# A change to a kernel

A Trainium2 kernel in raw Bass. Each change is traced through the code before it is run; then its result is given, and at the end why.

## The inputs

The reference program's inputs, by name, type and shape:

~~~text
dense_ctx: float32 [512, 16]
ids: int32 [512, 40]
tbl_0: float32 [1000, 64]
tbl_1: float32 [1000, 64]
tbl_2: float32 [1250, 64]
tbl_3: float32 [1000, 64]
tbl_4: float32 [1000, 64]
tbl_5: float32 [125000, 64]
tbl_6: float32 [12500, 64]
tbl_7: float32 [1000, 64]
tbl_8: float32 [12500, 64]
tbl_9: float32 [125000, 64]
tbl_10: float32 [125000, 64]
tbl_11: float32 [12500, 64]
tbl_12: float32 [1000, 64]
tbl_13: float32 [1000, 64]
tbl_14: float32 [1250, 64]
tbl_15: float32 [1250, 64]
tbl_16: float32 [12500, 64]
tbl_17: float32 [1000, 64]
tbl_18: float32 [12500, 64]
tbl_19: float32 [12500, 64]
tbl_20: float32 [1250, 64]
tbl_21: float32 [1000, 64]
tbl_22: float32 [1000, 64]
tbl_23: float32 [1000, 64]
tbl_24: float32 [12500, 64]
tbl_25: float32 [1250, 64]
tbl_26: float32 [1000, 64]
tbl_27: float32 [1250, 64]
tbl_28: float32 [1000, 64]
tbl_29: float32 [1000, 64]
tbl_30: float32 [1000, 64]
tbl_31: float32 [1000, 64]
tbl_32: float32 [1000, 64]
tbl_33: float32 [1000, 64]
tbl_34: float32 [1250, 64]
tbl_35: float32 [1250, 64]
tbl_36: float32 [1000, 64]
tbl_37: float32 [1000, 64]
tbl_38: float32 [12500, 64]
tbl_39: float32 [1000, 64]
W_top1: float32 [796, 512]
b_top1: float32 [512]
W_top2: float32 [512, 256]
b_top2: float32 [256]
W_top3: float32 [256, 1]
L0_rec_W: float32 [780, 64, 64]
~~~

## The kernel

This version passes the check below.

~~~python
from contextlib import ExitStack
import numpy as np
import concourse.bass as bass
from concourse import mybir
ALU = mybir.AluOpType
ACT = mybir.ActivationFunctionType
F32 = mybir.dt.float32
I32 = mybir.dt.int32
P = 128
B = 512
BT = B // P
F = 40
D = 64
NP = F // 2
N_DENSE = 16
N1, N2 = 512, 256
M1, M2 = N1 // P, N2 // P
ONE_HOT_PAIRS = (0, 2, 4, 6)
ONE_HOT_FIELDS = (0, 1, 3, 4, 7, 12, 13, 17)
TABLE_ROWS = 1000
TK = 8
KEPT = ((1, 3, 5, 7), (8, 9, 10, 11))
KEPT_PAIRS = KEPT[0] + KEPT[1]
ROWS_FROM = (8, 16)
ROW_PROD_SLOTS = (4, 2)
ROW_W_SLOTS = 2
ROW_SUMS = 16
ROW_EVERY = 2.0
CHUNK = 8
W_SLOTS = 4
Y_SLOTS = 3
G_UNITS = 8
ROW_SLOTS = 4
ROUND = 4
ROW_LAG = 2
BANK_ROUNDS = 8
SUM_LAG = 3
MIX_SLOTS = 2
LEAD = 5
EARLY_JOBS = {0: [("look", 0), ("look", 2), ("turn", 1)], 3: [("look", 4), ("turn", 3)], 11: [("turn", 5)],
              16: [("look", 6)]}
EARLY_PAIRS = 7
TK_STEP = 2
TK_STEPS = TK // TK_STEP
ROWS_AT = {0: [(n, i) for n in range(2) for i in range(TK_STEPS)] + [(2, 0), (2, 1)], 1: [(2, 2)], 2: [(2, 3)],
           4: [(3, 0)], 7: [(3, 1)], 10: [(3, 2)], 13: [(3, 3)]}
PARTIAL_PAIRS = 2
PARTIAL_EVERY = 4
SPACER = 128
PACED_FROM = 12
def plan_order():
    one_hot, others = list(ONE_HOT_FIELDS), [f for f in range(F) if f not in ONE_HOT_FIELDS]
    return [(one_hot if p // 2 in ONE_HOT_PAIRS else others).pop(0) for p in range(F)]
ORDER = plan_order()
GATHERED = [k for k in range(NP) if k not in ONE_HOT_PAIRS]
def plan_units():
    units = []
    for k in range(1, NP):
        own = [("cross", m, k) for m in range(k) if not any(k >= ROWS_FROM[q] and m in KEPT[q] for q in range(2))]
        if k % 4 == 3:
            own.insert(min(k, 6), ("inner", k // 4))
        units += own
    start = units.index(("cross", 0, ROWS_FROM[0]))
    behind = [[] for _ in units]
    for i in range(BT * (NP - ROWS_FROM[0])):
        k, bt = ROWS_FROM[0] + i // BT, i % BT
        behind[max(start + int(ROW_EVERY * i), units.index(("cross", 0, k)) + 2 * bt)].append(("rows", k, bt, 0))
    for k in range(ROWS_FROM[1], NP):
        for bt in range(BT):
            behind[units.index(("cross", 0, k)) + 2 * bt + 1].append(("rows", k, bt, 1))
    units = [u for unit, more in zip(units, behind) for u in [unit] + more]
    return units, {k: units.index(("cross", 0, k)) for k in range(1, NP)}
UNITS, FIRST = plan_units()
STEPS = len(UNITS)
SUMMED = [s for s, u in enumerate(UNITS) if u[0] != "rows"]
ROWED, ROWED_POOL = ([s for s, u in enumerate(UNITS) if u[0] == "rows" and u[3] == q] for q in range(2))
NUMBER = {s: n for units in (SUMMED, ROWED, ROWED_POOL) for n, s in enumerate(units)}
CHUNKS = -(-len(SUMMED) // CHUNK)
ROUNDS = -(-len(SUMMED) // ROUND)
EARLY_BANKS = 2 * PARTIAL_PAIRS
ROW_BANKS = (EARLY_BANKS - 1, EARLY_BANKS + 1)
BANKS = EARLY_BANKS + 3
ROW_GROUPS = NP - ROWS_FROM[0]
GROUPS_IN_BANK = P // ROW_SUMS
LAST_UNITS = len(SUMMED) - ROUND * (ROUNDS - 1)
DENSE_ROW = 16
Z_TURN_AT = ROWED[BT * GROUPS_IN_BANK - 1] + 8
assert STEPS == 195 and ROUNDS == EARLY_BANKS * BANK_ROUNDS + 1 and LAST_UNITS == ROUND - 1
assert ROW_SUMS * (NP - ROWS_FROM[0] + NP - ROWS_FROM[1]) == 2 * P
INNER_AT = {u[1]: s for s, u in enumerate(UNITS) if u[0] == "inner"}
def pairs_of(s):
    unit = UNITS[s]
    if unit[0] == "cross":
        _, m, k = unit
        return [(h, h, hh, 2 * m + h, 2 * k + hh) for h in range(2) for hh in range(2)]
    a = 4 * unit[1]
    return [(n % 2, n // 2, n % 2 ^ n // 2, 2 * (a + n) + n % 2, 2 * (a + n) + 1 - n % 2) for n in range(4)]
def w_columns(s, bank, half):
    at = bank if UNITS[s][0] == "inner" else half
    return slice(D * at, D * at + D)
def bank_of_round(r):
    return (0, 1, 2, EARLY_BANKS, BANKS - 1)[r // BANK_ROUNDS]
def z_row(s, bank, half):
    r, u = divmod(NUMBER[s], ROUND)
    return bank_of_round(r), 32 * u + 4 * (r % BANK_ROUNDS) + 2 * bank + half
def row_pairs(k, q):
    return [(h, 2 * n + hh, 2 * k + h, 2 * m + hh) for h in range(2) for n, m in enumerate(KEPT[q]) for hh in range(2)]
def row_sum(k, q, h, n):
    return ROW_SUMS * (k - ROWS_FROM[q] + ROW_GROUPS * q) + ROW_SUMS // 2 * h + n
ROW_UNITS = [(k, q) for q in range(2) for k in range(ROWS_FROM[q], NP)]
def plan_jobs():
    jobs_at = [[] for _ in range(STEPS)]
    for at, jobs in EARLY_JOBS.items():
        jobs_at[at] += jobs
    for k in range(EARLY_PAIRS, NP):
        jobs_at[FIRST[k] - LEAD].append(("turn", k))
    for q, s in INNER_AT.items():
        jobs_at[max(FIRST[4 * q + 3], s - 6)].append(("mix", q))
    for pair in range(PARTIAL_PAIRS):
        at = SUMMED[ROUND * BANK_ROUNDS * (2 + pair) - 1] + SUM_LAG + 3
        if pair == 1:
            at = max(at, Z_TURN_AT + 4)
        for m in range(M1):
            while any(job[0] == "turn" for jobs in jobs_at[at - PARTIAL_EVERY + 1:at + PARTIAL_EVERY] for job in jobs):
                at += 1
            jobs_at[at].append(("partial", pair, m))
            at += PARTIAL_EVERY
    jobs_at[Z_TURN_AT].append(("z_turn", 0))
    jobs_at[STEPS - 2].append(("z_turn", 1))
    return jobs_at
JOBS_AT = plan_jobs()
JOBS = [job for at in JOBS_AT for job in at]
TURNS = [job for job in JOBS if job[0] != "mix"]
TURN_SEQ = {job: n for n, job in enumerate(TURNS)}
EARLY_TURNS = sum(job[0] != "mix" for job in JOBS_AT[0])
TURN_BANK = [2 * Y_SLOTS - n if n < EARLY_TURNS else 2 * Y_SLOTS for n in range(len(TURNS))]
ON_DVE = [job[0] == "partial" and job[1] > 0 for job in TURNS]
LOOKS = [job[1] for job in TURNS if job[0] == "look"]
def plan_row_groups():
    at = []
    for k, q in ROW_UNITS:
        j, units = k - ROWS_FROM[q], (ROWED, ROWED_POOL)[q]
        free = units[BT * (j - ROW_W_SLOTS + 1) - 1] if j >= ROW_W_SLOTS else FIRST[EARLY_PAIRS - 1 if q == 0 else ROWS_FROM[1] - 2]
        at.append(max(c for c in range(CHUNKS) if c < W_SLOTS or SUMMED[CHUNK * (c - W_SLOTS + 1) - 1] <= free))
    return at
ROW_GROUP_AT = plan_row_groups()
assert LOOKS == list(ONE_HOT_PAIRS)
def round_at(s):
    last = s - SUM_LAG
    if last >= 0 and UNITS[last][0] != "rows" and NUMBER[last] % ROUND == ROUND - 1:
        return NUMBER[last] // ROUND
    return None
def last_of_round(r):
    return SUMMED[min(ROUND * r + ROUND, len(SUMMED)) - 1]
def dlrm_tower(nc, ids, ids_one_hot, row_numbers, small_tables, tables, dense_t, w_units, w_rows, w1, b1, w2, b2, w3, out):
    ctx = ExitStack()
    with ctx:
        def sb(name, shape, dt=F32):
            return ctx.enter_context(nc.sbuf_tensor(name, shape, dt))
        def ps(name, shape):
            return ctx.enter_context(nc.psum_tensor(name, shape, F32))
        def sem(name):
            return ctx.enter_context(nc.semaphore(name))
        ids_sb = sb("ids_sb", [P, BT, F], I32)
        ident = sb("ident", [P, P])
        selector = sb("selector", [P, 62])
        rows = sb("rows", [P, ROW_SLOTS, BT, 2 * D])
        kept = sb("kept", [P, 2, BT, 4, 2 * D])
        x = sb("x", [P, NP, B])
        numbers = sb("numbers", [P, TK])
        w_sb = sb("w_sb", [P, W_SLOTS, CHUNK * P])
        prod = sb("prod", [P, 2 * G_UNITS, B])
        z_sb = sb("z_sb", [P, BANKS, B])
        w3_sb = sb("w3_sb", [P, M2])
        b1_sb = sb("b1_sb", [P, M1])
        b2_sb = sb("b2_sb", [P, M2])
        x_mix = sb("x_mix", [P, MIX_SLOTS, 2, B])
        spacer = sb("spacer", [P, SPACER])
        with nc.sbuf_tensor("one_hot", [P, 2, TK, B], F32) as one_hot, \
                nc.sbuf_tensor("table", [P, len(LOOKS), 2, TK, D], F32) as table:
            pass
        row_prod = [sb("row_prod", [P, ROW_PROD_SLOTS[0], 2, B]), sb("row_prod_pool", [P, ROW_PROD_SLOTS[1], 2, B])]
        w_rows_sb = sb("w_rows_sb", [P, 2, ROW_W_SLOTS, B])
        z_rows = sb("z_rows", [P, BT, 2 * P])
        w1_sb = sb("w1_sb", [P, BANKS, N1])
        w2_sb = sb("w2_sb", [P, M1, N2])
        partial_sb = sb("partial_sb", [P, M1 - 1, B])
        partial = [partial_sb[:, m, :] for m in range(M1 - 1)] + [z_sb[:, 0, :]]
        ids_all = x[:, NP - 2 * len(LOOKS):NP, :].bitcast(I32)
        h1_sb = prod[:, 0:M1, :]
        h2_sb = prod[:, M1:M1 + M2, :]
        y_sb = prod[0:1, M1 + M2, :]
        y_ps = ps("y_ps", [P, Y_SLOTS, 2, B])
        z_ps = ps("z_ps", [P, B])
        t_ps = ps("t_ps", [P, B])[:]
        def turn_ps(n):
            bank = TURN_BANK[n]
            return t_ps if bank == 2 * Y_SLOTS else y_ps[:, bank // 2, bank % 2, :]
        h1_ps = [y_ps[:, m // 2, m % 2, :] for m in range(M1)]
        h2_ps = [y_ps[:, 2, m, :] for m in range(M2)]
        out_ps = t_ps[0:1, :]
        ids_loaded = sem("ids_loaded")
        gathered = [sem(f"gathered{s}") for s in range(len(KEPT_PAIRS) + ROW_SLOTS)]
        w_rows_loaded = [[sem(f"w_rows_loaded{q}_{s}") for s in range(ROW_W_SLOTS)] for q in range(2)]
        w_loaded = [sem(f"w_loaded{s}") for s in range(W_SLOTS)]
        table_loaded = [sem(f"table_loaded{n}") for n in range(len(LOOKS))]
        looked_loaded = [sem(f"looked_loaded{n}") for n in range(len(LOOKS))]
        numbers_loaded = sem("numbers_loaded")
        w1_loaded = sem("w1_loaded")
        mlp_loaded = sem("mlp_loaded")
        dense_loaded = sem("dense_loaded")
        ident_zeroed = sem("ident_zeroed")
        ident_ready = sem("ident_ready")
        spaced = sem("spaced")
        selector_zeroed = sem("selector_zeroed")
        selector_ready = sem("selector_ready")
        z_zeroed = sem("z_zeroed")
        one_hot_made = sem("one_hot_made")
        one_hot_used = sem("one_hot_used")
        turned = sem("turned")
        turn_on_act = sem("turn_on_act")
        turn_on_dve = sem("turn_on_dve")
        mixed = sem("mixed")
        y_ready = sem("y_ready")
        prod_ready = sem("prod_ready")
        round_summed = sem("round_summed")
        rows_summed = sem("rows_summed")
        rows_halved = sem("rows_halved")
        rows_by_pool = sem("rows_by_pool")
        z_saved = sem("z_saved")
        h1_summed = sem("h1_summed")
        h1_added = sem("h1_added")
        h1_ready = sem("h1_ready")
        h2_summed = sem("h2_summed")
        h2_ready = sem("h2_ready")
        out_summed = sem("out_summed")
        out_ready = sem("out_ready")
        out_stored = sem("out_stored")
        def rows_of(n):
            kept_pairs = len(KEPT_PAIRS)
            if n < kept_pairs:
                return n, 1
            return kept_pairs + (n - kept_pairs) % ROW_SLOTS, (n - kept_pairs) // ROW_SLOTS + 1
        def rows_ap(n, bt):
            place, _ = rows_of(n)
            if n < len(KEPT_PAIRS):
                return kept[:, place // 4, bt, place % 4, :]
            return rows[:, place - len(KEPT_PAIRS), bt, :]
        def wait_turn_done(eng, n):
            if ON_DVE[n]:
                eng.wait_ge(turn_on_dve, sum(ON_DVE[:n + 1]))
            else:
                eng.wait_ge(turn_on_act, n + 1 - sum(ON_DVE[:n + 1]))
        def wait_x(eng, k):
            wait_turn_done(eng, TURN_SEQ["look" if k in ONE_HOT_PAIRS else "turn", k])
        block = ctx.enter_context(nc.Block())
        @block.sync
        def _(sp):
            def load_weights(c):
                if c >= W_SLOTS:
                    sp.wait_ge(y_ready, SUMMED[CHUNK * (c - W_SLOTS + 1) - 1] + 1)
                sp.dma_start(w_sb[:, c % W_SLOTS, :], w_units[c]).then_inc(w_loaded[c % W_SLOTS], 16)
            def load_row_weights(n):
                k, q = ROW_UNITS[n]
                j, units = k - ROWS_FROM[q], (ROWED, ROWED_POOL)[q]
                if j >= ROW_W_SLOTS:
                    sp.wait_ge(y_ready, units[BT * (j - ROW_W_SLOTS + 1) - 1] + 1)
                else:
                    sp.wait_ge(turned, TURN_SEQ["look", LOOKS[-1]] + 1)
                sp.dma_start(w_rows_sb[:, q, j % ROW_W_SLOTS, :],
                             w_rows[n]).then_inc(w_rows_loaded[q][j % ROW_W_SLOTS], 16)
            def load_ids(n):
                for h in range(2):
                    sp.dma_start(ids_all[:, 2 * n + h, :], ids_one_hot[2 * n + h:2 * n + h + 1, :].to_broadcast([P, B])
                                 ).then_inc(looked_loaded[n], 16)
            def load_tables(n):
                for h in range(2):
                    sp.dma_start(table[:, n, h, :, :], small_tables[2 * n + h]).then_inc(table_loaded[n], 16)
            sp.dma_start(numbers[:], row_numbers).then_inc(numbers_loaded, 16)
            load_ids(0)
            sp.dma_start(ids_sb[:], ids.rearrange("(t p) f -> p t f", p=P)).then_inc(ids_loaded, 16)
            load_tables(0)
            load_ids(1)
            load_tables(1)
            load_weights(0)
            for n in range(2, len(LOOKS)):
                load_ids(n)
                load_tables(n)
            for c in range(1, CHUNKS):
                load_weights(c)
                for n in range(len(ROW_UNITS)):
                    if ROW_GROUP_AT[n] == c:
                        load_row_weights(n)
                if c == 5:
                    sp.wait_ge(z_zeroed, 1)
                    sp.dma_start(z_sb[DENSE_ROW:DENSE_ROW + N_DENSE, BANKS - 1, :],
                                 dense_t).then_inc(dense_loaded, 16)
                if c == 9:
                    sp.dma_start(w1_sb[:], w1).then_inc(w1_loaded, 16)
                if c == 11:
                    sp.dma_start(w2_sb[:], w2).then_inc(mlp_loaded, 16)
                    sp.dma_start(w3_sb[:], w3).then_inc(mlp_loaded, 16)
                    sp.dma_start(b1_sb[:], b1).then_inc(mlp_loaded, 16)
                    sp.dma_start(b2_sb[:], b2).then_inc(mlp_loaded, 16)
            sp.wait_ge(out_ready, 1)
            sp.dma_start(out.rearrange("b o -> o b"), y_sb).then_inc(out_stored, 16)
            sp.wait_ge(out_stored, 16)
        @block.gpsimd
        def _(pool):
            pool.memset(ident[:], 0.0).then_inc(ident_zeroed, 1)
            pool.wait_ge(ident_zeroed, 1)
            pool.affine_select(out=ident[:], in_=ident[:], compare_op=ALU.not_equal, fill=1.0, base=0,
                               pattern=[[-1, P]], channel_multiplier=1).then_inc(ident_ready, 1)
            def sum_rows(s):
                _, k, bt, q = UNITS[s]
                n, first = NUMBER[s], row_sum(k, q, 0, 0)
                prods = row_prod[1][:, n % ROW_PROD_SLOTS[1]].rearrange("p h (n e) -> p (h n) e", e=D)
                pool.wait_ge(prod_ready, s + 1)
                for level in range(5):
                    half = D >> level + 1
                    pool.tensor_tensor(prods[:, :, 0:half], prods[:, :, 0:half], prods[:, :, half:2 * half],
                                       ALU.add).then_inc(rows_halved, 1)
                    pool.wait_ge(rows_halved, 5 * n + level + 1)
                pool.tensor_tensor(z_rows[:, bt, first:first + ROW_SUMS], prods[:, :, 0], prods[:, :, 1],
                                   ALU.add).then_inc(rows_by_pool, 1)
            pool.wait_ge(ids_loaded, 16)
            summed = 0
            for n, k in enumerate(GATHERED):
                place, use = rows_of(n)
                if use > 1:
                    pool.wait_ge(turned, TURN_SEQ["turn", GATHERED[n - ROW_SLOTS]] + 1)
                for i in range(2 * BT):
                    h, bt = divmod(i, BT)
                    f = ORDER[2 * k + h]
                    if (at := 2 * BT * n + i) > 0:
                        pool.memset(spacer[:], 0.0).then_inc(spaced, 1)
                        pool.wait_ge(spaced, at)
                    if k >= PACED_FROM:
                        pace = FIRST[k - 2] + i * (FIRST[k - 1] - FIRST[k - 2]) // (2 * BT)
                        while summed < len(ROWED_POOL) and ROWED_POOL[summed] + 3 <= pace:
                            sum_rows(ROWED_POOL[summed])
                            summed += 1
                        pool.wait_ge(y_ready, pace)
                    pool.indirect_dma_start(
                        rows_ap(n, bt)[:, h * D:(h + 1) * D], None, tables[f],
                        bass.IndirectOffsetOnAxis(ap=ids_sb[:, bt, f:f + 1], axis=0),
                    ).then_inc(gathered[place], 16)
            for s in ROWED_POOL[summed:]:
                sum_rows(s)
        @block.scalar
        def _(act):
            def copy_turn(job):
                n = TURN_SEQ[job]
                if job[0] == "partial" and job[1]:
                    return
                act.wait_ge(turned, n + 1)
                if job[0] in ("look", "turn"):
                    act.activation(x[:, job[1], :], turn_ps(n), ACT.Copy).then_inc(turn_on_act, 1)
                elif job[0] == "z_turn":
                    act.activation(z_sb[:, ROW_BANKS[job[1]], :], turn_ps(n), ACT.Copy).then_inc(turn_on_act, 1)
                else:
                    act.activation(partial[job[2]], turn_ps(n), ACT.Copy).then_inc(turn_on_act, 1)
            def mix(q):
                if q >= MIX_SLOTS:
                    act.wait_ge(prod_ready, INNER_AT[q - MIX_SLOTS] + 1)
                for n in range(4):
                    k, into, other = 4 * q + n, D * (n % 2 ^ n // 2), D * (1 - n % 2)
                    wait_x(act, k)
                    act.activation(x_mix[into:into + D, q % MIX_SLOTS, n // 2, :], x[other:other + D, k, :],
                                   ACT.Copy).then_inc(mixed, 1)
            def save_bank(r):
                act.wait_ge(round_summed, r + 1)
                act.activation(z_sb[:, bank_of_round(r), :], z_ps[:], ACT.Copy).then_inc(z_saved, 1)
            def sum_rows(s):
                _, k, bt, q = UNITS[s]
                act.wait_ge(prod_ready, s + 1)
                for h in range(2):
                    for n in range(ROW_SUMS // 2):
                        own = row_prod[0][:, NUMBER[s] % ROW_PROD_SLOTS[0], h, D * n:D * n + D]
                        column = row_sum(k, q, h, n)
                        ins = act.activation(own, own, ACT.Copy, accum_out=z_rows[:, bt, column:column + 1])
                ins.then_inc(rows_summed, 1)
            for s in range(STEPS):
                for job in JOBS_AT[s]:
                    if job[0] == "mix":
                        mix(job[1])
                    else:
                        copy_turn(job)
                if (r := round_at(s)) is not None and r % BANK_ROUNDS == BANK_ROUNDS - 1:
                    save_bank(r)
                if s - ROW_LAG in ROWED:
                    sum_rows(s - ROW_LAG)
            save_bank(ROUNDS - 1)
            act.wait_ge(mlp_loaded, 64)
            for m in range(M1):
                act.wait_ge(h1_added, m + 1)
                act.activation(h1_sb[:, m, :], partial[m], ACT.Relu, bias=b1_sb[:, m:m + 1]).then_inc(h1_ready, 1)
            for m in range(M2):
                act.wait_ge(h2_summed, m + 1)
                act.activation(h2_sb[:, m, :], h2_ps[m], ACT.Relu, bias=b2_sb[:, m:m + 1]).then_inc(h2_ready, 1)
            act.wait_ge(out_summed, 1)
            act.activation(y_sb, out_ps, ACT.Copy).then_inc(out_ready, 1)
        @block.vector
        def _(dve):
            dve.memset(selector[:], 0.0).then_inc(selector_zeroed, 1)
            dve.memset(z_sb[:, BANKS - 1, :], 0.0).then_inc(z_zeroed, 1)
            dve.wait_ge(selector_zeroed, 1)
            for n in range(2):
                dve.memset(selector[D * n:D * n + D, 30 + n:31 + n], 1.0).then_inc(selector_ready, 1)
            def make_rows(n, step):
                if n == 0 and step == 0:
                    dve.wait_ge(numbers_loaded, 16)
                if step == 0:
                    dve.wait_ge(looked_loaded[n], 32)
                if n > 0 and step < TK_STEPS - 1:
                    dve.wait_ge(one_hot_used, (TK_STEPS - 1) * (n - 1) + step + 1)
                elif n > 0:
                    dve.wait_ge(turned, TURN_SEQ["look", LOOKS[n - 1]] + 1)
                for k in range(TK_STEP * step, TK_STEP * step + TK_STEP):
                    for h in range(2):
                        ins = dve.tensor_scalar(one_hot[:, h, k, :], ids_all[:, 2 * n + h, :],
                                                numbers[:, k:k + 1], None, ALU.is_equal)
                ins.then_inc(one_hot_made, 1)
            def add_partial(job):
                n = TURN_SEQ[job]
                dve.wait_ge(turned, n + 1)
                dve.tensor_tensor(partial[job[2]], turn_ps(n), partial[job[2]], ALU.add).then_inc(turn_on_dve, 1)
            def multiply(s):
                unit, n = UNITS[s], NUMBER[s]
                if unit[0] == "rows":
                    q = unit[3]
                    if n >= ROW_PROD_SLOTS[q]:
                        dve.wait_ge((rows_summed, rows_by_pool)[q], n - ROW_PROD_SLOTS[q] + 1)
                    if n == 0:
                        for place in range(4 * q, 4 * q + 4):
                            dve.wait_ge(gathered[place], 16 * 2 * BT)
                    leaf = kept[:, q, unit[2]:unit[2] + 1, :, :].rearrange("p o n d -> p o (n d)")
                    dve.wait_ge(y_ready, s + 1)
                    dve.tensor_tensor(row_prod[q][:, n % ROW_PROD_SLOTS[q]], y_ps[:, s % Y_SLOTS],
                                      leaf.to_broadcast([P, 2, B]), ALU.mult).then_inc(prod_ready, 1)
                    return
                if n >= G_UNITS:
                    dve.wait_ge(round_summed, (n - G_UNITS) // ROUND + 1)
                if unit[0] == "cross":
                    if unit[1] == 0:
                        wait_x(dve, unit[2])
                    leaf = x[:, unit[2]:unit[2] + 1, :].to_broadcast([P, 2, B])
                else:
                    dve.wait_ge(mixed, 4 * unit[1] + 4)
                    leaf = x_mix[:, unit[1] % MIX_SLOTS, :, :]
                at = 2 * (n % G_UNITS)
                dve.wait_ge(y_ready, s + 1)
                dve.tensor_tensor(prod[:, at:at + 2, :], y_ps[:, s % Y_SLOTS], leaf, ALU.mult).then_inc(prod_ready, 1)
            for s in range(STEPS):
                for n, step in ROWS_AT.get(s, ()):
                    make_rows(n, step)
                for job in JOBS_AT[s]:
                    if job[0] == "partial" and job[1]:
                        add_partial(job)
                multiply(s)
            for m in range(M1):
                dve.wait_ge(h1_summed, m + 1)
                dve.tensor_tensor(partial[m], h1_ps[m], partial[m], ALU.add).then_inc(h1_added, 1)
        @block.tensor
        def _(pe):
            def look_up(pair, dst):
                n = LOOKS.index(pair)
                pe.wait_ge(table_loaded[n], 32)
                for k in range(TK):
                    if k % TK_STEP == 0:
                        pe.wait_ge(one_hot_made, TK_STEPS * n + k // TK_STEP + 1)
                    for h in range(2):
                        ins = pe.matmul(dst[D * h:D * h + D, :], table[:, n, h, k, :], one_hot[:, h, k, :],
                                        start=(k == 0), stop=(k == TK - 1))
                    if k == TK - 1:
                        ins.then_inc(turned, 1)
                    elif k % TK_STEP == TK_STEP - 1:
                        ins.then_inc(one_hot_used, 1)
            def turn(job):
                n = TURN_SEQ[job]
                dst = turn_ps(n)
                if TURN_BANK[n] in TURN_BANK[:n]:
                    wait_turn_done(pe, max(i for i in range(n) if TURN_BANK[i] == TURN_BANK[n]))
                if job[0] == "look":
                    look_up(job[1], dst)
                elif job[0] == "turn":
                    at = GATHERED.index(job[1])
                    place, use = rows_of(at)
                    pe.wait_ge(gathered[place], 16 * 2 * BT * use)
                    for bt in range(BT):
                        ins = pe.transpose(dst[:, P * bt:P * bt + P], rows_ap(at, bt), ident[:])
                    ins.then_inc(turned, 1)
                elif job[0] == "z_turn":
                    own = slice(P * job[1], P * job[1] + P)
                    pe.wait_ge(rows_summed, BT * (ROW_GROUPS if job[1] else GROUPS_IN_BANK))
                    if job[1]:
                        pe.wait_ge(rows_by_pool, len(ROWED_POOL))
                    for bt in range(BT):
                        ins = pe.transpose(dst[:, P * bt:P * bt + P], z_rows[:, bt, own], ident[:])
                    ins.then_inc(turned, 1)
                else:
                    _, pair, m = job
                    if m == 0:
                        if pair == 0:
                            pe.wait_ge(w1_loaded, 16)
                        pe.wait_ge(z_saved, 2 + pair)
                        if pair == 1:
                            wait_turn_done(pe, TURN_SEQ["z_turn", 0])
                    for b in (2 * pair, 2 * pair + 1):
                        ins = pe.matmul(dst, w1_sb[:, b, P * m:P * m + P], z_sb[:, b, :],
                                        start=(b % 2 == 0), stop=(b % 2 == 1))
                    ins.then_inc(turned, 1)
            def multiply(s):
                unit, c = UNITS[s], NUMBER[s] // CHUNK
                if unit[0] == "rows":
                    if unit[2] == 0:
                        j, q = unit[1] - ROWS_FROM[unit[3]], unit[3]
                        pe.wait_ge(w_rows_loaded[q][j % ROW_W_SLOTS], 16 * (j // ROW_W_SLOTS + 1))
                elif NUMBER[s] % CHUNK == 0:
                    pe.wait_ge(w_loaded[c % W_SLOTS], 16 * (c // W_SLOTS + 1))
                if s >= Y_SLOTS:
                    pe.wait_ge(prod_ready, s - Y_SLOTS + 1)
                elif any(bank // 2 == s for bank in TURN_BANK[:EARLY_TURNS]):
                    wait_turn_done(pe, max(n for n in range(EARLY_TURNS) if TURN_BANK[n] // 2 == s))
                at, slot = P * (NUMBER[s] % CHUNK), s % Y_SLOTS
                low, high = slice(0, D), slice(D, P)
                if unit[0] == "rows":
                    _, k, bt, q = unit
                    for h, own in enumerate((low, high)):
                        ins = pe.matmul(y_ps[:, slot, h, :], x[own, k, P * bt:P * bt + P],
                                        w_rows_sb[own, q, (k - ROWS_FROM[q]) % ROW_W_SLOTS, :], start=True, stop=True)
                    ins.then_inc(y_ready, 1)
                    return
                if unit[0] == "cross":
                    _, m, k = unit
                    if m == 0:
                        wait_x(pe, k)
                    if k == 1:
                        wait_x(pe, 0)
                    for h, own in enumerate((low, high)):
                        ins = pe.matmul(y_ps[:, slot, h, :], w_sb[own, c % W_SLOTS, at:at + P], x[own, m, :],
                                        start=True, stop=True)
                    ins.then_inc(y_ready, 1)
                    return
                for bank in range(2):
                    for h, own in enumerate((low, high)):
                        ins = pe.matmul(y_ps[(low, high)[h ^ bank], slot, bank, :],
                                        w_sb[own, c % W_SLOTS, at + D * bank:at + D * bank + D],
                                        x[own, 4 * unit[1] + 2 * bank + h, :], start=True, stop=True)
                ins.then_inc(y_ready, 1)
            def sum_round(r):
                units = range(ROUND * r, min(ROUND * r + ROUND, len(SUMMED)))
                pe.wait_ge(prod_ready, last_of_round(r) + 1)
                if r == 0:
                    pe.wait_ge(selector_ready, 2)
                elif r % BANK_ROUNDS == 0:
                    pe.wait_ge(z_saved, r // BANK_ROUNDS)
                row = 4 * (r % BANK_ROUNDS)
                for n in range(2):
                    for u in units:
                        last = n == 1 and (r % BANK_ROUNDS == BANK_ROUNDS - 1 or u + ROUND >= len(SUMMED))
                        q = 32 * (u % ROUND)
                        ins = pe.matmul(z_ps[q:q + 32, :], selector[:, 30 - row - 2 * n:62 - row - 2 * n],
                                        prod[:, 2 * (u % G_UNITS) + n, :],
                                        start=(n == 0 and row == 0), stop=last)
                if r == ROUNDS - 1:
                    pe.wait_ge(dense_loaded, 16)
                    ins = pe.matmul(z_ps[32 * LAST_UNITS:32 * LAST_UNITS + 32, :], ident[:, 0:32], z_sb[:, BANKS - 1, :],
                                    start=True, stop=True)
                ins.then_inc(round_summed, 1)
            def first_layer(b, m):
                if m == 0 and b == ROW_BANKS[1]:
                    wait_turn_done(pe, TURN_SEQ["z_turn", 1])
                elif m == 0:
                    pe.wait_ge(z_saved, 4 if b == EARLY_BANKS else 5)
                return pe.matmul(h1_ps[m], w1_sb[:, b, P * m:P * m + P], z_sb[:, b, :],
                                 start=(b == EARLY_BANKS), stop=(b == BANKS - 1))
            pe.wait_ge(ident_ready, 1)
            for s in range(STEPS):
                for job in JOBS_AT[s]:
                    if job[0] != "mix":
                        turn(job)
                multiply(s)
                if (r := round_at(s)) is not None:
                    sum_round(r)
            for r in range(ROUNDS - 1):
                if last_of_round(r) + SUM_LAG >= STEPS:
                    sum_round(r)
            assert STEPS % Y_SLOTS == 0
            pe.wait_ge(prod_ready, STEPS - 2)
            for m in range(2):
                first_layer(EARLY_BANKS, m)
            sum_round(ROUNDS - 1)
            pe.wait_ge(prod_ready, STEPS)
            for b in range(EARLY_BANKS, BANKS):
                for m in range(2 if b == EARLY_BANKS else 0, M1):
                    ins = first_layer(b, m)
                    if b == BANKS - 1:
                        ins.then_inc(h1_summed, 1)
            pe.wait_ge(mlp_loaded, 64)
            for k in range(M1):
                pe.wait_ge(h1_ready, k + 1)
                for m in range(M2):
                    ins = pe.matmul(h2_ps[m], w2_sb[:, k, P * m:P * m + P], h1_sb[:, k, :],
                                    start=(k == 0), stop=(k == M1 - 1))
                    if k == M1 - 1:
                        ins.then_inc(h2_summed, 1)
            for k in range(M2):
                pe.wait_ge(h2_ready, k + 1)
                ins = pe.matmul(out_ps, w3_sb[:, k:k + 1], h2_sb[:, k, :], start=(k == 0), stop=(k == M2 - 1))
            ins.then_inc(out_summed, 1)
def pair_numbers():
    return {p: n for n, p in enumerate(zip(*np.triu_indices(F, k=1)))}
def lay_out_units(w):
    number = pair_numbers()
    laid = np.zeros((CHUNKS, P, CHUNK, P), w.dtype)
    for s in SUMMED:
        c, at = divmod(NUMBER[s], CHUNK)
        for rows, bank, half, i, j in pairs_of(s):
            i, j = ORDER[i], ORDER[j]
            m = w[number[(i, j)]] if i < j else w[number[(j, i)]].T
            laid[c, D * rows:D * rows + D, at, w_columns(s, bank, half)] = m
    return laid.reshape(CHUNKS, P, CHUNK * P)
def lay_out_rows(w):
    number = pair_numbers()
    laid = np.zeros((len(ROW_UNITS), P, B), w.dtype)
    for at, (k, q) in enumerate(ROW_UNITS):
        for h, n, i, j in row_pairs(k, q):
            i, j = ORDER[i], ORDER[j]
            laid[at, D * h:D * h + D, D * n:D * n + D] = w[number[(i, j)]] if i < j else w[number[(j, i)]].T
    return laid
def lay_out_top1(w):
    number = pair_numbers()
    laid = np.zeros((P, BANKS, N1), w.dtype)
    for s in SUMMED:
        for _, bank, half, i, j in pairs_of(s):
            z_bank, row = z_row(s, bank, half)
            i, j = ORDER[i], ORDER[j]
            laid[row, z_bank] = w[number[(min(i, j), max(i, j))]]
    for k, q in ROW_UNITS:
        for h, n, i, j in row_pairs(k, q):
            z_bank, row = divmod(row_sum(k, q, h, n), P)
            i, j = ORDER[i], ORDER[j]
            laid[row, ROW_BANKS[z_bank]] = w[number[(min(i, j), max(i, j))]]
    dense_row = 32 * LAST_UNITS + DENSE_ROW
    laid[dense_row:dense_row + N_DENSE, BANKS - 1] = w[len(number):]
    return laid
def lay_out_table(t):
    laid = np.zeros((P * TK, D), t.dtype)
    laid[:TABLE_ROWS] = t
    return laid.reshape(P, TK, D)
def kernel(**inputs):
    import concourse.bacc as _bacc
    from concourse.bass_utils import run_bass_kernel_spmd as _run
    a = {name: np.ascontiguousarray(x) for name, x in inputs.items()}
    gathered = [f for f in range(F) if f not in ONE_HOT_FIELDS]
    arrays = {
        "in_ids": a["ids"],
        "in_ids_one_hot": np.ascontiguousarray(a["ids"][:, ONE_HOT_FIELDS].T),
        "in_row_numbers": np.arange(P * TK, dtype=np.float32).reshape(P, TK),
        "in_small_tables": np.stack([lay_out_table(a[f"tbl_{f}"]) for f in ONE_HOT_FIELDS]),
        **{f"in_tbl_{f}": a[f"tbl_{f}"] for f in gathered},
        "in_dense_t": np.ascontiguousarray(a["dense_ctx"].T),
        "in_w_units": lay_out_units(a["L0_rec_W"]),
        "in_w_rows": lay_out_rows(a["L0_rec_W"]),
        "in_w1": lay_out_top1(a["W_top1"]),
        "in_b1": np.ascontiguousarray(a["b_top1"].reshape(M1, P).T),
        "in_w2": np.ascontiguousarray(a["W_top2"].reshape(M1, P, N2).transpose(1, 0, 2)),
        "in_b2": np.ascontiguousarray(a["b_top2"].reshape(M2, P).T),
        "in_w3": np.ascontiguousarray(a["W_top3"].reshape(M2, P).T),
    }
    nc = _bacc.Bacc("TRN2", target_bir_lowering=False, num_devices=1)
    ap = {name: nc.dram_tensor(name, x.shape, mybir.dt.from_np(x.dtype), kind="ExternalInput").ap()
          for name, x in arrays.items()}
    out = nc.dram_tensor("out_y", (B, 1), F32, kind="ExternalOutput").ap()
    dlrm_tower(nc, ap["in_ids"], ap["in_ids_one_hot"], ap["in_row_numbers"], ap["in_small_tables"],
               {f: ap[f"in_tbl_{f}"] for f in gathered}, ap["in_dense_t"], ap["in_w_units"], ap["in_w_rows"],
               ap["in_w1"], ap["in_b1"], ap["in_w2"], ap["in_b2"], ap["in_w3"], out)
    r = _run(nc, [arrays], core_ids=[0])
    return r.results[0]["out_y"]
~~~

## The check

Each version is built for the chip and then run in the instruction-level simulator with its race detector on. The run must end, and the outputs must be finite and agree with the reference within bounds. A version can fail by a data race, a semaphore race, a deadlock, NaN or inf, wrong values, a read of memory that it has not written, or a refusal by the build. The simulator fills memory that was never written with NaN and refuses most reads of bytes that still belong to an earlier tile.

## Change 1, to the kernel above

~~~diff
--- before.py
+++ after.py
@@ -21,11 +21,11 @@
 TK = 8
 KEPT = ((1, 3, 5, 7), (8, 9, 10, 11))
 KEPT_PAIRS = KEPT[0] + KEPT[1]
-ROWS_FROM = (8, 16)
+ROWS_FROM = (9, 16)
 ROW_PROD_SLOTS = (4, 2)
 ROW_W_SLOTS = 2
 ROW_SUMS = 16
-ROW_EVERY = 2.0
+ROW_EVERY = (2.5, 1.8)
 CHUNK = 8
 W_SLOTS = 4
 Y_SLOTS = 3
@@ -61,10 +61,14 @@
             own.insert(min(k, 6), ("inner", k // 4))
         units += own
     start = units.index(("cross", 0, ROWS_FROM[0]))
+    before_pool = units.index(("cross", 0, ROWS_FROM[1])) - start
     behind = [[] for _ in units]
     for i in range(BT * (NP - ROWS_FROM[0])):
         k, bt = ROWS_FROM[0] + i // BT, i % BT
-        behind[max(start + int(ROW_EVERY * i), units.index(("cross", 0, k)) + 2 * bt)].append(("rows", k, bt, 0))
+        at = ROW_EVERY[0] * i
+        if at > before_pool:
+            at = before_pool + ROW_EVERY[1] * (i - before_pool / ROW_EVERY[0])
+        behind[max(start + int(at), units.index(("cross", 0, k)) + 2 * bt)].append(("rows", k, bt, 0))
     for k in range(ROWS_FROM[1], NP):
         for bt in range(BT):
             behind[units.index(("cross", 0, k)) + 2 * bt + 1].append(("rows", k, bt, 1))
@@ -85,8 +89,9 @@
 LAST_UNITS = len(SUMMED) - ROUND * (ROUNDS - 1)
 DENSE_ROW = 16
 Z_TURN_AT = ROWED[BT * GROUPS_IN_BANK - 1] + 8
-assert STEPS == 195 and ROUNDS == EARLY_BANKS * BANK_ROUNDS + 1 and LAST_UNITS == ROUND - 1
-assert ROW_SUMS * (NP - ROWS_FROM[0] + NP - ROWS_FROM[1]) == 2 * P
+assert STEPS == 195 and ROUNDS == EARLY_BANKS * BANK_ROUNDS + 2 and LAST_UNITS == ROUND - 1
+ROW_COLUMNS = ROW_SUMS * (NP - ROWS_FROM[0] + NP - ROWS_FROM[1])
+assert P < ROW_COLUMNS <= 2 * P
 INNER_AT = {u[1]: s for s, u in enumerate(UNITS) if u[0] == "inner"}
 def pairs_of(s):
     unit = UNITS[s]
@@ -137,12 +142,15 @@
 ON_DVE = [job[0] == "partial" and job[1] > 0 for job in TURNS]
 LOOKS = [job[1] for job in TURNS if job[0] == "look"]
 def plan_row_groups():
-    at = []
-    for k, q in ROW_UNITS:
+    groups = []
+    for n, (k, q) in enumerate(ROW_UNITS):
         j, units = k - ROWS_FROM[q], (ROWED, ROWED_POOL)[q]
-        free = units[BT * (j - ROW_W_SLOTS + 1) - 1] if j >= ROW_W_SLOTS else FIRST[EARLY_PAIRS - 1 if q == 0 else ROWS_FROM[1] - 2]
-        at.append(max(c for c in range(CHUNKS) if c < W_SLOTS or SUMMED[CHUNK * (c - W_SLOTS + 1) - 1] <= free))
-    return at
+        free = FIRST[EARLY_PAIRS - 1 if q == 0 else ROWS_FROM[1] - 2]
+        if j >= ROW_W_SLOTS:
+            free = units[BT * (j - ROW_W_SLOTS + 1) - 1]
+        c = max(c for c in range(CHUNKS) if c < W_SLOTS or SUMMED[CHUNK * (c - W_SLOTS + 1) - 1] <= free)
+        groups.append((free, n, c))
+    return [(n, c) for _, n, c in sorted(groups)]
 ROW_GROUP_AT = plan_row_groups()
 assert LOOKS == list(ONE_HOT_PAIRS)
 def round_at(s):
@@ -181,7 +189,7 @@
             pass
         row_prod = [sb("row_prod", [P, ROW_PROD_SLOTS[0], 2, B]), sb("row_prod_pool", [P, ROW_PROD_SLOTS[1], 2, B])]
         w_rows_sb = sb("w_rows_sb", [P, 2, ROW_W_SLOTS, B])
-        z_rows = sb("z_rows", [P, BT, 2 * P])
+        z_rows = sb("z_rows", [P, BT, ROW_COLUMNS])
         w1_sb = sb("w1_sb", [P, BANKS, N1])
         w2_sb = sb("w2_sb", [P, M1, N2])
         partial_sb = sb("partial_sb", [P, M1 - 1, B])
@@ -288,8 +296,8 @@
                 load_tables(n)
             for c in range(1, CHUNKS):
                 load_weights(c)
-                for n in range(len(ROW_UNITS)):
-                    if ROW_GROUP_AT[n] == c:
+                for n, behind in ROW_GROUP_AT:
+                    if behind == c:
                         load_row_weights(n)
                 if c == 5:
                     sp.wait_ge(z_zeroed, 1)
@@ -357,7 +365,8 @@
                 if job[0] in ("look", "turn"):
                     act.activation(x[:, job[1], :], turn_ps(n), ACT.Copy).then_inc(turn_on_act, 1)
                 elif job[0] == "z_turn":
-                    act.activation(z_sb[:, ROW_BANKS[job[1]], :], turn_ps(n), ACT.Copy).then_inc(turn_on_act, 1)
+                    own = slice(0, ROW_COLUMNS - P if job[1] else P)
+                    act.activation(z_sb[own, ROW_BANKS[job[1]], :], turn_ps(n)[own, :], ACT.Copy).then_inc(turn_on_act, 1)
                 else:
                     act.activation(partial[job[2]], turn_ps(n), ACT.Copy).then_inc(turn_on_act, 1)
             def mix(q):
@@ -491,12 +500,12 @@
                         ins = pe.transpose(dst[:, P * bt:P * bt + P], rows_ap(at, bt), ident[:])
                     ins.then_inc(turned, 1)
                 elif job[0] == "z_turn":
-                    own = slice(P * job[1], P * job[1] + P)
+                    own = slice(P * job[1], min(P * job[1] + P, ROW_COLUMNS))
                     pe.wait_ge(rows_summed, BT * (ROW_GROUPS if job[1] else GROUPS_IN_BANK))
                     if job[1]:
                         pe.wait_ge(rows_by_pool, len(ROWED_POOL))
                     for bt in range(BT):
-                        ins = pe.transpose(dst[:, P * bt:P * bt + P], z_rows[:, bt, own], ident[:])
+                        ins = pe.transpose(dst[0:own.stop - own.start, P * bt:P * bt + P], z_rows[:, bt, own], ident[:])
                     ins.then_inc(turned, 1)
                 else:
                     _, pair, m = job
@@ -566,14 +575,15 @@
                 if r == ROUNDS - 1:
                     pe.wait_ge(dense_loaded, 16)
                     ins = pe.matmul(z_ps[32 * LAST_UNITS:32 * LAST_UNITS + 32, :], ident[:, 0:32], z_sb[:, BANKS - 1, :],
-                                    start=True, stop=True)
+                                    start=False, stop=True)
                 ins.then_inc(round_summed, 1)
             def first_layer(b, m):
                 if m == 0 and b == ROW_BANKS[1]:
                     wait_turn_done(pe, TURN_SEQ["z_turn", 1])
                 elif m == 0:
                     pe.wait_ge(z_saved, 4 if b == EARLY_BANKS else 5)
-                return pe.matmul(h1_ps[m], w1_sb[:, b, P * m:P * m + P], z_sb[:, b, :],
+                own = slice(0, ROW_COLUMNS - P if b == ROW_BANKS[1] else P)
+                return pe.matmul(h1_ps[m], w1_sb[own, b, P * m:P * m + P], z_sb[own, b, :],
                                  start=(b == EARLY_BANKS), stop=(b == BANKS - 1))
             pe.wait_ge(ident_ready, 1)
             for s in range(STEPS):
~~~

### Trace

1. The diff, hunk by hunk.
 - `ROWS_FROM` becomes (9, 16) and `ROW_EVERY` a pair, so rows of pair 8 become cross units.
 - `plan_units` uses two spacings. `UNITS`, `FIRST`, `ROWED` and many jobs move.
 - The asserts now want 195 steps and 34 rounds. `ROW_COLUMNS` is new.
 - `plan_row_groups` returns a list sorted by `free`, and the SP loop follows it (`w_rows_sb`, `w_rows_loaded`).
 - `z_rows` shrinks to `ROW_COLUMNS`.
 - The z_turn copy, transpose and slices change (`t_ps`, `z_sb` bank 5).
 - The dense matmul gets `start=False` (`z_ps` quadrant 3).
 - `first_layer` contracts fewer rows for bank 5.

2. Counts. Summed units per k are 1, 2, 4, 4, 5, 6, 8, 8 for k=1..8 (38), then 5, 6, 8, 8, 9, 10, 12 for k=9..15 (58), then 8, 9, 10, 12 for k=16..19 (39). The total is 135. Row units are 44 + 16 = 60, so `STEPS` is 195. `ROUNDS` = ceil(135/4) = 34 = 4·8+2, and `LAST_UNITS` = 135−132 = 3. `ROW_COLUMNS` = 16·(11+4) = 240, within 128 < 240 <= 256. The asserts hold.

3. Row positions. `start` = 38 and `before_pool` = 96−38 = 58.
 - i=0..3 give 38, 40, 43, 45.
 - i=23 gives 38+57 = 95. i=24 exceeds 58, so 58+1.8·0.8 = 59.44 gives 97.
 - i=31 gives 38+72 = 110.
 - i=43 gives 58+1.8·19.8 = 93.64, so 131, against `units.index(("cross", 0, 19)) + 6` = 129. The result is 131.
 - Pool rows for k=19 fall at 124, 126, 128, 130.
 Every position lies at or past the cross unit with m=0 of its k, so `wait_x(pe, k)` comes before each read of `x[own, k, ...]`.

4. Row weights on SP. Could the sorted list block a chunk load? The j=2 group of q=0 has `free` = `ROWED[3]` = 49 and c=8, since `SUMMED[39]` = 40 and `SUMMED[47]` = 51. At c=16 the frees are 135, 149, 152, 163, ascending. Each `free` below the last chunk lies before the next chunk's wait, so the `y_ready` waits on SP rise monotonically. The first groups additionally wait on the last look, at PE step 16, whose tables were loaded earlier. No cycle starts here.

5. Overlay. `one_hot` takes 32768 bytes, exactly `row_prod`, `row_prod_pool` and `w_rows_sb` (16384+8192+8192). `z_rows` is now 3840 bytes, so `w1_sb` begins 256 bytes lower over `table`. Its DMA sits at c=9, behind `y_ready` >= `SUMMED[47]` + 1 = 52. The last look is at PE step 16, and matmuls complete in program order, so the table reads are finished.

6. Dense matmul. Is `start=False` on quadrant 3 sound? Round 32 holds units 128..131, and u=131 writes `z_ps[96:128]` with `start=(n == 0 and row == 0)` true at n=0, all 512 columns. The Trainium skill's page on PSUM states that a matmul without the first flag adds where the bit is set, and that the last flag has no effect. The dense matmul therefore adds `z_sb` rows 0..31. Rows 0..15 are zero by the memset, and rows 16..31 land on 112..127. Round 33 uses rows 4..6 and 7 of quadrants 0..2 only. `lay_out_top1` puts dense at 32·3+16 = 112. The values are right; a start here would have erased row sums 96..99.

7. Slices of 112. z_turn 1 transposes [128, 112] into `dst[0:112, ...]`. The copy writes `z_sb[0:112, 5, :]`, and `first_layer(5, m)` reads the same 112 rows with matching `w1_sb` rows. Nothing reads the unwritten rows 112..127. Operands are legal and start at partition 0.

8. First z_turn. `ROWED[31]` has position 110: 110 + 31 + 7 = 148 for its summed unit, so 149, and `Z_TURN_AT` = 157. ACT sums unit 149 at step 151, before its own copy at 157. PE's `rows_summed` >= 32 is met. Partials of pair 1 land at 161, 165, 173, 177 (169 holds a turn), all under 195. Closed.

9. Second z_turn: `jobs_at[STEPS - 2].append(("z_turn", 1))` is at step 193. PE there runs `pe.wait_ge(rows_summed, BT * (ROW_GROUPS if job[1] else GROUPS_IN_BANK))`, which is 4·11 = 44. Who gives the 44th increment? Only ACT, in `sum_rows(s - ROW_LAG)`. The last q=0 row unit stands behind summed index 131; all pool rows are at 130 or lower, and only summed 132, 133, 134 follow. These are steps 192, 193, 194, so `ROWED[43]` = 191 (check: 131+43+16 = 190, plus 1). ACT therefore sums it at s = 193.

10. Order on ACT inside s = 193. `for job in JOBS_AT[s]:` comes first and calls `copy_turn(("z_turn", 1))`, which does `act.wait_ge(turned, n + 1)`. The line `if s - ROW_LAG in ROWED: sum_rows(s - ROW_LAG)` comes after it. z_turn 1 is the last of `TURNS`, so that count of `turned` needs exactly the PE transposes of z_turn 1, and PE holds them until `rows_summed` is 44. `rows_summed` is 43 at that point. ACT waits for PE and PE waits for ACT.

11. Could another increment break the cycle? `rows_summed` is incremented in no other block; GpSimd increments `rows_by_pool` and `rows_halved`. `turned` is incremented only by PE, in order. Neither wait can be met.

12. Why the older plan escaped: its last row sat at max(30+94, 119+6) = 125, step 125+47+15+1 = 188, summed by ACT at 190, ahead of 193. The new spacing pushes it three steps later.

13. Does something fail earlier? Steps up to 192 show no cycle: a q=0 row product waits for the sum of the row four earlier, which ACT performs two steps after that row. No race, unwritten read or illegal operand was found in the changed lines. The forecast is a certain deadlock on every schedule at step 193, between ACT's wait on `turned` and PE's wait on `rows_summed`.

Verdict before the run: it deadlocks (chance of passing: 3 in 100).

### Result

The version deadlocked.

~~~text
DeadlockException: Deadlock detected!
simulate(): machine quiescent with 18 timeline(s) still parked — deadlock:
  Core 0: ACT waits for PE, PE waits for ACT.
  Core 0: ACT is stuck at I-1881 (Activation, kernel.py:369): turned (Sem141) is 29 and must be >= 30. PE I-3778 (Matmult, kernel.py:508) would add 1, but comes 4 instructions after I-3774, where PE is stuck.
  Core 0: PE is stuck at I-3774 (EventSemaphore, just before kernel.py:508): rows_summed (Sem148) is 43 and must be >= 44. ACT I-1898 (Activation, kernel.py:390) would add 1, but comes 16 instructions after I-1881, where ACT is stuck.
  Core 0: PL is stuck at I-3852 (EventSemaphore, just a
~~~

## Why change 1 failed

Another version passed the same check. Against the failing version:

~~~diff
--- before.py
+++ after.py
@@ -114,7 +114,7 @@
     return ROW_SUMS * (k - ROWS_FROM[q] + ROW_GROUPS * q) + ROW_SUMS // 2 * h + n
 ROW_UNITS = [(k, q) for q in range(2) for k in range(ROWS_FROM[q], NP)]
 def plan_jobs():
-    jobs_at = [[] for _ in range(STEPS)]
+    jobs_at = [[] for _ in range(STEPS + 1)]
     for at, jobs in EARLY_JOBS.items():
         jobs_at[at] += jobs
     for k in range(EARLY_PAIRS, NP):
@@ -131,7 +131,7 @@
             jobs_at[at].append(("partial", pair, m))
             at += PARTIAL_EVERY
     jobs_at[Z_TURN_AT].append(("z_turn", 0))
-    jobs_at[STEPS - 2].append(("z_turn", 1))
+    jobs_at[STEPS].append(("z_turn", 1))
     return jobs_at
 JOBS_AT = plan_jobs()
 JOBS = [job for at in JOBS_AT for job in at]
@@ -400,6 +400,7 @@
                 if s - ROW_LAG in ROWED:
                     sum_rows(s - ROW_LAG)
             save_bank(ROUNDS - 1)
+            copy_turn(JOBS_AT[STEPS][0])
             act.wait_ge(mlp_loaded, 64)
             for m in range(M1):
                 act.wait_ge(h1_added, m + 1)
@@ -567,7 +568,7 @@
                 row = 4 * (r % BANK_ROUNDS)
                 for n in range(2):
                     for u in units:
-                        last = n == 1 and (r % BANK_ROUNDS == BANK_ROUNDS - 1 or u + ROUND >= len(SUMMED))
+                        last = n == 1 and (r % BANK_ROUNDS == BANK_ROUNDS - 1 or r == ROUNDS - 1)
                         q = 32 * (u % ROUND)
                         ins = pe.matmul(z_ps[q:q + 32, :], selector[:, 30 - row - 2 * n:62 - row - 2 * n],
                                         prod[:, 2 * (u % G_UNITS) + n, :],
@@ -584,7 +585,7 @@
                     pe.wait_ge(z_saved, 4 if b == EARLY_BANKS else 5)
                 own = slice(0, ROW_COLUMNS - P if b == ROW_BANKS[1] else P)
                 return pe.matmul(h1_ps[m], w1_sb[own, b, P * m:P * m + P], z_sb[own, b, :],
-                                 start=(b == EARLY_BANKS), stop=(b == BANKS - 1))
+                                 start=(b == EARLY_BANKS), stop=(b == ROW_BANKS[1]))
             pe.wait_ge(ident_ready, 1)
             for s in range(STEPS):
                 for job in JOBS_AT[s]:
@@ -602,10 +603,13 @@
                 first_layer(EARLY_BANKS, m)
             sum_round(ROUNDS - 1)
             pe.wait_ge(prod_ready, STEPS)
-            for b in range(EARLY_BANKS, BANKS):
-                for m in range(2 if b == EARLY_BANKS else 0, M1):
+            for m in range(2, M1):
+                first_layer(EARLY_BANKS, m)
+            turn(JOBS_AT[STEPS][0])
+            for b in (BANKS - 1, ROW_BANKS[1]):
+                for m in range(M1):
                     ins = first_layer(b, m)
-                    if b == BANKS - 1:
+                    if b == ROW_BANKS[1]:
                         ins.then_inc(h1_summed, 1)
             pe.wait_ge(mlp_loaded, 64)
             for k in range(M1):
~~~

At step 193 the two engines wait on each other. `jobs_at[STEPS - 2].append(("z_turn", 1))` puts the last turn there. PE first waits for `rows_summed` to reach `BT * ROW_GROUPS` = 4·11 = 44. The 44th increment belongs to `ROWED[43]`. The new spacing puts that row behind summed unit 131: 58 + 1.8·19.8 = 93.64, and 38 + 93 = 131. Its step is 131 + 1 + 43 + 16 = 191, so ACT sums it at s = 193 through `if s - ROW_LAG in ROWED`. In the same iteration ACT runs `copy_turn` first, and that needs `turned` >= 30, the increment behind PE's wait. The message shows both counts, 29 of 30 and 43 of 44. The rule comes from the code, plus in-order issue on each engine.

In the passing kernel the last row was step 188, summed at 190.

The repair moves z_turn 1 to `jobs_at[STEPS]`. ACT copies it after the loop and after `save_bank(ROUNDS - 1)`. PE turns it after `sum_round(ROUNDS - 1)`, so every row sum and the last bank save can proceed. This cures the cycle. Taking bank 5 last, with its stop flag, follows from the later turn.

A chip would hang too (not run): neither increment can be issued, whatever the timing.

The trace in hindsight. The forecast was right, and by the real cause. Steps 9 and 10 decided it: 44 required, 43 available, and `copy_turn` ahead of `sum_rows` inside s = 193. Recounted and agreeing: 135 summed units, 34 rounds, 240 columns, frees 135, 149, 152, 163, `ROWED[31]` = 149, partials at 161, 165, 173, 177, and the old last row at 188. The message settles the two counts and that nothing stopped the run earlier. It does not settle step 6: round 32 already marks u = 131 with stop before the dense matmul adds. The other version leaves that group open. Whether the simulator minds was not run; by the Trainium skill's page on PSUM the stop flag has no effect on hardware.

To carry over. When a schedule change moves the last producing unit, recompute the step at which its lagged increment is issued, and compare it, including the order inside one loop iteration, with every wait that needs the full count at a fixed step such as `STEPS - 2`.
